# A change to a kernel

A Trainium2 kernel in Tile for eight cores. Each change is traced through the code before it is run; then its result is given, and at the end why.

## The inputs

From the reference program:

~~~python
kernel_name = 'mk_macaron_d1_jaxref_r8_1d2403'
_drawn_inputs = setup_float32
def setup_float32(seed: int=0):
    np.random.seed(seed)
    _w = jnp.asarray
    def _L0_attn_setup():
        import jax, jax.numpy as jnp
        import numpy as np
        FP32_EPS = 1.1920929e-07
        def rms_norm(x):
            return x * jax.lax.rsqrt(jnp.mean(x * x, axis=-1, keepdims=True) + FP32_EPS)
        key = jax.random.key(0)
        k1, k2, k3, k4 = jax.random.split(key, 4)
        n_embd, n_qkv = (128, 128)
        B, T = (4, 1024)
        def casted_init(k, out_f, in_f):
            s = 3.0 ** 0.5 * in_f ** (-0.5)
            return jax.random.uniform(k, (out_f, in_f), jnp.float32, -s, s)
        return {'x': jax.random.normal(k1, (B, T, n_embd), jnp.float32), 'w_qkv': casted_init(k2, 3 * n_qkv, n_embd), 'w_swiglu': casted_init(k3, 2 * n_embd, n_qkv), 'w_out': casted_init(k4, n_embd, n_embd)}
    _L0_attn_in = _L0_attn_setup()
    def _L0_ffn_setup():
        import jax, jax.numpy as jnp
        import numpy as np
        B, S, D, F, E, NS, K = (2, 128, 128, 512, 8, 8, 2)
        FS = F // NS
        key = jax.random.key(0)
        ks = jax.random.split(key, 8)
        scale = 0.02
        return {'hidden_states': jax.random.normal(ks[0], (B, S, D), jnp.float32), 'gate_W': jax.random.normal(ks[1], (E, D), jnp.float32) * scale, 'w1_e': jax.random.normal(ks[2], (E, D, F), jnp.float32) * scale, 'w3_e': jax.random.normal(ks[3], (E, D, F), jnp.float32) * scale, 'w2_e': jax.random.normal(ks[4], (E, F, D), jnp.float32) * scale, 'w1_s': jax.random.normal(ks[5], (NS, D, FS), jnp.float32) * scale, 'w3_s': jax.random.normal(ks[6], (NS, D, FS), jnp.float32) * scale, 'w2_s': jax.random.normal(ks[7], (NS, FS, D), jnp.float32) * scale}
    _L0_ffn_in = _L0_ffn_setup()
    _d = {'L0_attn_x': _L0_attn_in['x'], 'L0_attn_w_qkv': _L0_attn_in['w_qkv'], 'L0_attn_w_swiglu': _L0_attn_in['w_swiglu'], 'L0_attn_w_out': _L0_attn_in['w_out'], 'L0_ffn_gate_W': _L0_ffn_in['gate_W'], 'L0_ffn_w1_e': _L0_ffn_in['w1_e'], 'L0_ffn_w3_e': _L0_ffn_in['w3_e'], 'L0_ffn_w2_e': _L0_ffn_in['w2_e'], 'L0_ffn_w1_s': _L0_ffn_in['w1_s'], 'L0_ffn_w3_s': _L0_ffn_in['w3_s'], 'L0_ffn_w2_s': _L0_ffn_in['w2_s']}
    _x0 = _d['L0_attn_x']
    _d['L0_attn_x'] = jax.random.normal(jax.random.fold_in(jax.random.key(0), 1), (16, 256, 128), dtype=_x0.dtype)
    del _x0
    return _d
def setup_float32(seed=0):
    import zlib
    import numpy as np
    out = dict(_drawn_inputs(seed))
    spreads = {}
    factors = {'L0_attn_w_qkv': 5.879,
     'L0_attn_w_swiglu': 5.195,
     'L0_attn_w_out': 5.105,
     'L0_ffn_gate_W': 8.0,
     'L0_ffn_w1_e': 8.0,
     'L0_ffn_w3_e': 8.0,
     'L0_ffn_w2_e': 8.0,
     'L0_ffn_w1_s': 8.0,
     'L0_ffn_w3_s': 8.0,
     'L0_ffn_w2_s': 8.0}
    for name, (base, spread) in spreads.items():
        noise = np.random.default_rng([zlib.crc32(name.encode()), seed]).standard_normal(out[name].shape)
        drawn = base * np.exp(spread * noise) if base else spread * noise
        out[name] = jnp.asarray(drawn.astype(out[name].dtype))
    for name, factor in factors.items():
        out[name] = (out[name] * factor).astype(out[name].dtype)
    return out
def setup_inputs():
    return {k: jnp.asarray(v).astype(jnp.bfloat16) for k, v in setup_float32(0).items()}
~~~

## The kernel

This version passes the check below. Lines that stand in the diff are not repeated here, as marked.

~~~python
import math
from concourse import mybir
F32 = mybir.dt.float32
BF16 = mybir.dt.bfloat16
ACT = mybir.ActivationFunctionType
ALU = mybir.AluOpType
# ... lines 7 to 12 stand in the diff
    nc = tc.nc
    x_in = ins["L0_attn_x"]
# ... lines 15 to 26 stand in the diff
        nc.sync.dma_start(out=xb[:, 0:1], in_=xv[:, 0:1])
        gw_r = cp.tile([8, 128], BF16, name="gw_r")
        nc.sync.dma_start(out=gw_r[:], in_=ins["L0_ffn_gate_W"][:, :])
        w1s = cp.tile([128, 8, 64], BF16, name="w1s")
        w3s = cp.tile([128, 8, 64], BF16, name="w3s")
        w2s = cp.tile([128, 4, 128], BF16, name="w2s")
        nc.sync.dma_start(out=w1s[:], in_=ins["L0_ffn_w1_s"].rearrange("n d f -> d n f"))
        nc.sync.dma_start(out=w3s[:], in_=ins["L0_ffn_w3_s"].rearrange("n d f -> d n f"))
        nc.sync.dma_start(out=xb[:, 1:4], in_=xv[:, 1:4])
        nc.sync.dma_start(out=w2s[:], in_=ins["L0_ffn_w2_s"].rearrange("n f d -> (n f) d").rearrange("(p c) d -> p c d", c=4))
        w1g, w3g, w2g = {}, {}, {}
        wdram = (ins["L0_ffn_w1_e"], ins["L0_ffn_w3_e"], ins["L0_ffn_w2_e"])
        watt_r = cp.tile([128, 6, 128], BF16, name="watt_r")
        for e in range(8):
            t1 = cp.tile([128, 512], BF16, name=f"w1_{e}")
            t3 = cp.tile([128, 512], BF16, name=f"w3_{e}")
            t2 = cp.tile([128, 4, 128], BF16, name=f"w2_{e}")
            nc.sync.dma_start(out=t1[:], in_=wdram[0][e])
            nc.sync.dma_start(out=t3[:], in_=wdram[1][e])
            nc.sync.dma_start(out=t2[:], in_=wdram[2][e].rearrange("(p c) d -> p c d", c=4))
            w1g[e], w3g[e], w2g[e] = t1, t3, t2
        nc.sync.dma_start(out=watt_r[:, 0:3], in_=ins["L0_attn_w_qkv"].rearrange("(c p) d -> p c d", p=128))
        nc.sync.dma_start(out=watt_r[:, 3:5], in_=ins["L0_attn_w_swiglu"].rearrange("(c p) d -> p c d", p=128))
        nc.sync.dma_start(out=watt_r[:, 5], in_=ins["L0_attn_w_out"][:, :])
        ident = cp.tile([128, 128], BF16, name="ident")
        triu = cp.tile([128, 128], BF16, name="triu")
        ones = cp.tile([128, 128], BF16, name="ones")
        nc.vector.memset(ones[:], 1.0)
        nc.gpsimd.affine_select(out=ident[:], in_=ones[:], pattern=[[-1, 128]], compare_op=ALU.is_equal, fill=0.0, base=0, channel_multiplier=1)
        negh = cp.tile([128, 2], F32, name="negh")
        nc.vector.memset(negh[:], -0.5)
        neg1 = cp.tile([128, 8], F32, name="neg1")
        nc.vector.memset(neg1[:], -1.0)
        qkeps = cp.tile([128, 2], F32, name="qkeps")
        nc.vector.memset(qkeps[:, 0:1], 4.0 * EPS2)
        nc.vector.memset(qkeps[:, 1:2], 16.0 * EPS2)
        nc.gpsimd.affine_select(out=triu[:], in_=ones[:], pattern=[[1, 128]], compare_op=ALU.is_ge, fill=0.0, base=0, channel_multiplier=-1)
        gw_ps = pm.tile([128, 8], BF16, name="m")
        nc.tensor.transpose(gw_ps[:], gw_r[:], ident[:8, :8])
# ... lines 66 to 267 stand in the diff
~~~

## The check

Each version is built for the chip and then run in the instruction-level simulator with its race detector on. The run must end, and the outputs must be finite and agree with the reference within bounds. A version can fail by a data race, a semaphore race, a deadlock, NaN or inf, wrong values, a read of memory that it has not written, or a refusal by the build. The simulator fills memory that was never written with NaN and refuses most reads of bytes that still belong to an earlier tile. Tile gives a tile its slot at its first write; tiles of one tag take their slots in the order in which the code first writes them, while other ready work may be reordered; a deadlock over slots is found when the kernel is built.

## Change 1, to the kernel above

~~~diff
--- before.py
+++ after.py
@@ -7,6 +7,69 @@
 EPS = 1e-5
 EPS2 = 1.1920929e-07
 NCH = 4
+NB = {"h": 2, "u": 2, "acc": 1, "m": 3}
+OFF = (3, 6)
+PE, AC, DV, PL = "PE", "Activation", "DVE", "Pool"
+SEND = {PE: 0.21, AC: 0.17, DV: 0.18, PL: 0.10, "DMA": 0.0}
+class Op:
+    __slots__ = ("eng", "dur", "fn", "deps", "prio", "alloc", "frees", "end", "pending", "ready", "users", "at")
+class Sched:
+    def __init__(self):
+        self.ops = []
+    def add(self, eng, dur, fn, deps=(), prio=0.0, alloc=None, frees=(), at=0.0):
+        op = Op()
+        op.eng, op.dur, op.fn, op.prio = eng, dur, fn, (prio, len(self.ops))
+        op.deps = [d for d in deps if d is not None]
+        op.alloc, op.frees, op.end, op.users, op.at = alloc, list(frees), None, [], at
+        op.ready = at
+        op.pending = len(op.deps)
+        for d in op.deps:
+            d.users.append(op)
+        self.ops.append(op)
+        return op
+    def run(self):
+        free = {k: [0.0] * n for k, n in NB.items()}
+        clock = {PE: 0.0, AC: 0.0, DV: 0.0, PL: 0.0}
+        pool = {e: [o for o in self.ops if o.eng == e and o.pending == 0] for e in clock}
+        order = []
+        left = len(self.ops)
+        while left:
+            best = None
+            for e, ops in pool.items():
+                t = clock[e]
+                for o in ops:
+                    s = max(t, o.ready)
+                    if o.alloc:
+                        if not free[o.alloc]:
+                            continue
+                        s = max(s, min(free[o.alloc]))
+                    key = (s, o.prio)
+                    if best is None or key < best[0]:
+                        best = (key, o, s)
+            assert best is not None, "no operation can start"
+            _, o, s = best
+            pool[o.eng].remove(o)
+            o.end = s + o.dur
+            clock[o.eng] = o.end
+            if o.alloc:
+                free[o.alloc].remove(min(free[o.alloc]))
+            for k in o.frees:
+                free[k].append(o.end + SEND[o.eng])
+            for u in o.users:
+                lag = SEND[o.eng] if (o.eng != PE or u.eng != PE) else 0.0
+                if o.eng == u.eng and o.eng in (AC, DV):
+                    lag = 0.13
+                if u.eng == PL and o.eng != PL:
+                    lag += 0.05
+                u.ready = max(u.ready, o.end + lag)
+                u.pending -= 1
+                if u.pending == 0:
+                    pool[u.eng].append(u)
+            order.append((s, len(order), o))
+            left -= 1
+        for _, _, o in order:
+            o.fn()
+        return max(clock.values())
 def input_shard_spec():
     return {"L0_attn_x": (("core_a", "core_b", "hbm"), None, None)}
 def kernel(tc, ins, outs):
@@ -15,12 +78,12 @@
     out = outs[0]
     with (
         tc.sbuf_pool(name="const", bufs=1) as cp,
-        tc.sbuf_pool(name="work", bufs=4) as wp,
-        tc.sbuf_pool(name="hot", bufs=4) as hp,
-        tc.psum_pool(name="psh", bufs=2) as ph,
-        tc.psum_pool(name="psu", bufs=3) as pu,
-        tc.psum_pool(name="psa", bufs=1) as pa,
-        tc.psum_pool(name="psm", bufs=2) as pm,
+        tc.sbuf_pool(name="work", bufs=8) as wp,
+        tc.sbuf_pool(name="hot", bufs=20) as hp,
+        tc.psum_pool(name="psh", bufs=NB["h"]) as ph,
+        tc.psum_pool(name="psu", bufs=NB["u"]) as pu,
+        tc.psum_pool(name="psa", bufs=NB["acc"]) as pa,
+        tc.psum_pool(name="psm", bufs=NB["m"]) as pm,
     ):
         xb = cp.tile([128, NCH, 128], BF16, name="xb")
         xv = x_in.rearrange("s (j p) d -> p (s j) d", p=128)
@@ -66,202 +129,313 @@
         gwT = cp.tile([128, 8], BF16, name="gwT")
         nc.vector.tensor_copy(gwT[:], gw_ps[:])
         nc.vector.tensor_scalar(out=w2s[:], in0=w2s[:], scalar1=0.03125, scalar2=None, op0=ALU.mult)
-        def stats(x, extra):
-            st = wp.tile([128, 6], F32, name="st")
-            mv = wp.tile([128, 2], F32, name="mv")
-            nc.vector.bn_stats(st[:], x)
-            nc.vector.bn_aggr(mv[:], st[:])
+        S = Sched()
+        T = {}
+        def tl(pool, shape, dt, name):
+            return pool.tile(shape, dt, name=name)
+        def vop(eng, dur, key, pool, shape, dt, emit, deps, prio, tag=None, **kw):
+            def fn():
+                if key is not None:
+                    T[key] = pool.tile(shape, dt, name=tag or key)
+                emit()
+            return S.add(eng, dur, fn, deps, prio, **kw)
+        def stats(k, x, extra, prio, deps):
             n = 2 if extra else 1
-            ve = wp.tile([128, 2], F32, name="ve")
-            nc.vector.tensor_scalar(out=ve[:, 0:1], in0=mv[:, 1:2], scalar1=EPS, scalar2=None, op0=ALU.add)
-            if extra:
-                nc.vector.tensor_scalar(out=ve[:, 1:2], in0=mv[:, 1:2], scalar1=1.0 + EPS2, scalar2=EPS2 * EPS, op0=ALU.mult, op1=ALU.add)
-            rs = wp.tile([128, 2], F32, name="rs")
-            nc.gpsimd.tensor_tensor(out=rs[:, 0:n], in0=ve[:, 0:n], in1=negh[:, 0:n], op=ALU.pow)
-            return mv, rs
-        def transposed(src, name, pool):
-            ps = pm.tile([128, 128], BF16, name="m")
-            nc.tensor.transpose(ps[:], src, ident[:])
-            sb = pool.tile([128, 128], BF16, name=name)
-            nc.scalar.copy(out=sb[:], in_=ps[:])
-            return sb
-        def prep(x, tag):
-            mv, rs = stats(x, False)
-            xn = wp.tile([128, 128], BF16, name="xn")
-            nc.vector.tensor_scalar(out=xn[:], in0=x, scalar1=mv[:, 0:1], scalar2=rs[:, 0:1], op0=ALU.subtract, op1=ALU.mult)
-            xnT = transposed(xn[:], f"xnT{tag}", cp)
-            lg = pm.tile([128, 8], F32, name="m")
-            nc.tensor.matmul(lg[:], lhsT=xnT[:], rhs=gwT[:], start=True, stop=True)
-            mx = wp.tile([128, 8], F32, name="mx")
-            nc.vector.max(out=mx[:], in_=lg[:])
-            z = wp.tile([128, 8], F32, name="z")
-            nc.vector.tensor_scalar(out=z[:], in0=lg[:], scalar1=mx[:, 0:1], scalar2=-0.5, op0=ALU.subtract, op1=ALU.mult)
-            t = wp.tile([128, 8], F32, name="t")
-            nc.scalar.activation(out=t[:], in_=z[:], func=ACT.Tanh)
-            a = wp.tile([128, 8], F32, name="a")
-            nc.vector.tensor_scalar(out=a[:], in0=t[:], scalar1=1.0, scalar2=None, op0=ALU.add)
-            r = wp.tile([128, 8], F32, name="r")
-            nc.vector.reciprocal(r[:], a[:])
-            ex = wp.tile([128, 8], F32, name="ex")
-            sm = wp.tile([128, 1], F32, name="sm")
-            nc.vector.scalar_tensor_tensor(out=ex[:], in0=r[:], scalar=2.0, in1=neg1[:], op0=ALU.mult, op1=ALU.add, accum_out=sm[:])
-            rsm = wp.tile([128, 1], F32, name="rsm")
-            nc.vector.reciprocal(rsm[:], sm[:])
-            g0 = wp.tile([128, 8], F32, name="g0")
-            nc.vector.scalar_tensor_tensor(out=g0[:], in0=lg[:], scalar=mx[:, 1:2], in1=ex[:], op0=ALU.is_ge, op1=ALU.mult)
-            gt = wp.tile([128, 8], BF16, name="gt")
-            nc.vector.tensor_scalar(out=gt[:], in0=g0[:], scalar1=rsm[:, 0:1], scalar2=0.25, op0=ALU.mult, op1=ALU.mult)
-            xg = cp.tile([128, 8, 128], BF16, name=f"xg{tag}")
+            def f1():
+                T[k + "st"] = wp.tile([128, 6], F32, name="st")
+                nc.vector.bn_stats(T[k + "st"][:], x())
+            o1 = S.add(DV, 0.202, f1, deps, prio)
+            def f2():
+                T[k + "mv"] = wp.tile([128, 2], F32, name="mv")
+                nc.vector.bn_aggr(T[k + "mv"][:], T[k + "st"][:])
+            o2 = S.add(DV, 0.075, f2, [o1], prio)
+            def f3():
+                mv = T[k + "mv"]
+                ve = T[k + "ve"] = wp.tile([128, 2], F32, name="ve")
+                nc.vector.tensor_scalar(out=ve[:, 0:1], in0=mv[:, 1:2], scalar1=EPS, scalar2=None, op0=ALU.add)
+                if extra:
+                    nc.vector.tensor_scalar(out=ve[:, 1:2], in0=mv[:, 1:2], scalar1=1.0 + EPS2, scalar2=EPS2 * EPS, op0=ALU.mult, op1=ALU.add)
+            o3 = S.add(DV, 0.07 * n, f3, [o2], prio)
+            def f4():
+                rs = T[k + "rs"] = wp.tile([128, 2], F32, name="rs")
+                nc.gpsimd.tensor_tensor(out=rs[:, 0:n], in0=T[k + "ve"][:, 0:n], in1=negh[:, 0:n], op=ALU.pow)
+            return S.add(PL, 0.345 + 0.16 * n, f4, [o3], prio)
+        def transposed(k, src, prio, deps):
+            def f1():
+                T[k + "ps"] = pm.tile([128, 128], BF16, name="m")
+                nc.tensor.transpose(T[k + "ps"][:], src(), ident[:])
+            o1 = S.add(PE, 0.066, f1, deps, prio, alloc="m")
+            def f2():
+                T[k] = cp.tile([128, 128], BF16, name=k)
+                nc.scalar.copy(out=T[k][:], in_=T[k + "ps"][:])
+            return S.add(AC, 0.158, f2, [o1], prio, frees=["m"])
+        def prep(k, x, prio, deps):
+            o = stats(k, x, False, prio, deps)
+            def f():
+                T[k + "xn"] = wp.tile([128, 128], BF16, name="xn")
+                nc.vector.tensor_scalar(out=T[k + "xn"][:], in0=x(), scalar1=T[k + "mv"][:, 0:1], scalar2=T[k + "rs"][:, 0:1], op0=ALU.subtract, op1=ALU.mult)
+            oxn = S.add(DV, 0.256, f, [o], prio)
+            oT = transposed(k + "xnT", lambda: T[k + "xn"][:], prio, [oxn])
+            def f():
+                T[k + "lg"] = pm.tile([128, 8], F32, name="m")
+                nc.tensor.matmul(T[k + "lg"][:], lhsT=T[k + "xnT"][:], rhs=gwT[:], start=True, stop=True)
+            o = S.add(PE, 0.03, f, [oT], prio, alloc="m")
+            def f():
+                lg = T[k + "lg"]
+                mx = T[k + "mx"] = wp.tile([128, 8], F32, name="mx")
+                nc.vector.max(out=mx[:], in_=lg[:])
+                z = T[k + "z"] = wp.tile([128, 8], F32, name="z")
+                nc.vector.tensor_scalar(out=z[:], in0=lg[:], scalar1=mx[:, 0:1], scalar2=-0.5, op0=ALU.subtract, op1=ALU.mult)
+                mk = T[k + "mk"] = wp.tile([128, 8], F32, name="mk")
+                nc.vector.tensor_scalar(out=mk[:], in0=lg[:], scalar1=mx[:, 1:2], scalar2=0.25, op0=ALU.is_ge, op1=ALU.mult)
+            o = S.add(DV, 0.5, f, [o], prio, frees=["m"])
+            def f():
+                t = T[k + "t"] = wp.tile([128, 8], F32, name="t")
+                nc.scalar.activation(out=t[:], in_=T[k + "z"][:], func=ACT.Tanh)
+            o = S.add(AC, 0.1, f, [o], prio)
+            def f():
+                a = wp.tile([128, 8], F32, name="a")
+                nc.vector.tensor_scalar(out=a[:], in0=T[k + "t"][:], scalar1=1.0, scalar2=None, op0=ALU.add)
+                r = wp.tile([128, 8], F32, name="r")
+                nc.vector.reciprocal(r[:], a[:])
+                ex = wp.tile([128, 8], F32, name="ex")
+                sm = wp.tile([128, 1], F32, name="sm")
+                nc.vector.scalar_tensor_tensor(out=ex[:], in0=r[:], scalar=2.0, in1=neg1[:], op0=ALU.mult, op1=ALU.add, accum_out=sm[:])
+                rsm = wp.tile([128, 1], F32, name="rsm")
+                nc.vector.reciprocal(rsm[:], sm[:])
+                gt = T[k + "gt"] = wp.tile([128, 8], BF16, name="gt")
+                nc.vector.scalar_tensor_tensor(out=gt[:], in0=ex[:], scalar=rsm[:, 0:1], in1=T[k + "mk"][:], op0=ALU.mult, op1=ALU.mult)
+            o = S.add(DV, 1.0, f, [o], prio)
+            xo_ = []
             for eg in range(2):
-                dg = wp.tile([128, 4, 128], BF16, name="dg")
-                nc.gpsimd.tensor_tensor(
-                    out=dg[:],
-                    in0=ident[:].unsqueeze(1).broadcast_to([128, 4, 128]),
-                    in1=gt[:, eg * 4:eg * 4 + 4].unsqueeze(2).broadcast_to([128, 4, 128]),
-                    op=ALU.mult)
-                xg_ps = pm.tile([128, 4, 128], F32, name="m")
-                nc.tensor.matmul(xg_ps[:], lhsT=xn[:], rhs=dg[:], start=True, stop=True)
-                nc.scalar.copy(out=xg[:, eg * 4:eg * 4 + 4], in_=xg_ps[:])
-            return xnT, xg
+                def f(eg=eg):
+                    if eg == 0:
+                        T[k + "xg"] = cp.tile([128, 8, 128], BF16, name=k + "xg")
+                    dg = T[k + f"dg{eg}"] = wp.tile([128, 4, 128], BF16, name="dg")
+                    nc.gpsimd.tensor_tensor(
+                        out=dg[:],
+                        in0=ident[:].unsqueeze(1).broadcast_to([128, 4, 128]),
+                        in1=T[k + "gt"][:, eg * 4:eg * 4 + 4].unsqueeze(2).broadcast_to([128, 4, 128]),
+                        op=ALU.mult)
+                o1 = S.add(PL, 0.995, f, [o], prio)
+                def f(eg=eg):
+                    ps = T[k + f"xgp{eg}"] = pm.tile([128, 4, 128], F32, name="m")
+                    nc.tensor.matmul(ps[:], lhsT=T[k + "xn"][:], rhs=T[k + f"dg{eg}"][:], start=True, stop=True)
+                o2 = S.add(PE, 0.263, f, [o1], prio, alloc="m")
+                def f(eg=eg):
+                    nc.scalar.copy(out=T[k + "xg"][:, eg * 4:eg * 4 + 4], in_=T[k + f"xgp{eg}"][:])
+                xo_.append(S.add(AC, 0.478, f, [o2], prio, frees=["m"]))
+            return oT, xo_
         w1sf = w1s[:].rearrange("p n f -> p (n f)")
         w3sf = w3s[:].rearrange("p n f -> p (n f)")
-        class Stream:
-            pend = []
-        def second(item):
-            g, w2, acc, first, last, fin = item
-            for c in range(4):
-                nc.tensor.matmul(acc[:], lhsT=g[:, c], rhs=w2[:, c], start=first and c == 0, stop=last and c == 3)
-            if fin is not None:
-                fin(acc)
-        def ffn(xnT, xg, fin):
-            acc = None
-            for e in [-1] + list(range(8)):
+        st = {"step": 0, "prevS": None}
+        def ffn(k, oT, oxg, wat):
+            ostart = None
+            for b in range(9):
+                e = b - 1
+                p = 1000.0 + st["step"]
+                st["step"] += 1
                 if e < 0:
-                    w1, w3, w2, mv3 = w1sf, w3sf, w2s, xnT[:]
+                    w1, w3, w2 = w1sf, w3sf, w2s
                 else:
-                    w1, w3, w2, mv3 = w1g[e][:], w3g[e][:], w2g[e], xg[:, e]
+                    w1, w3, w2 = w1g[e][:], w3g[e][:], w2g[e]
                 w1 = w1.rearrange("p (q c) -> p c q", c=4)
                 w3 = w3.rearrange("p (q c) -> p c q", c=4)
-                h = ph.tile([128, 4, 128], F32, name="h")
-                u = pu.tile([128, 4, 128], F32, name="u")
-                for c in range(4):
-                    nc.tensor.matmul(h[:, c], lhsT=w1[:, c], rhs=xnT[:], start=True, stop=True)
-                for c in range(4):
-                    nc.tensor.matmul(u[:, c], lhsT=w3[:, c], rhs=mv3, start=True, stop=True)
-                sg = hp.tile([128, 4, 128], BF16, name="sg")
-                nc.scalar.activation(out=sg[:], in_=h[:], func=ACT.Silu)
-                g = hp.tile([128, 4, 128], BF16, name="g")
-                nc.vector.tensor_tensor(out=g[:], in0=sg[:], in1=u[:], op=ALU.mult)
-                Stream.pend.append([g, w2, acc, e < 0, e == 7, fin if e == 7 else None])
-                if len(Stream.pend) > 2:
-                    it = Stream.pend[0]
-                    if it[3]:
-                        it[2] = pa.tile([128, 128], F32, name="acc")
-                        Stream.acc = it[2]
-                    it[2] = Stream.acc
-                    second(Stream.pend.pop(0))
-        def flush():
-            while Stream.pend:
-                it = Stream.pend.pop(0)
-                it[2] = Stream.acc
-                second(it)
+                kk = f"{k}_{b}"
+                at = wat[b]
+                def f(kk=kk, w1=w1):
+                    h = T[kk + "h"] = ph.tile([128, 4, 128], F32, name="h")
+                    for c in range(4):
+                        nc.tensor.matmul(h[:, c], lhsT=w1[:, c], rhs=T[k + "xnT"][:], start=True, stop=True)
+                oh = S.add(PE, 0.263, f, [oT], p, alloc="h", at=at)
+                def f(kk=kk, w3=w3, e=e):
+                    u = T[kk + "u"] = pu.tile([128, 4, 128], F32, name="u")
+                    mv3 = T[k + "xnT"][:] if e < 0 else T[k + "xg"][:, e]
+                    for c in range(4):
+                        nc.tensor.matmul(u[:, c], lhsT=w3[:, c], rhs=mv3, start=True, stop=True)
+                ou = S.add(PE, 0.263, f, [oT, oh, None if e < 0 else oxg[e // 4]], p, alloc="u", at=at + 0.4)
+                def f(kk=kk):
+                    sg = T[kk + "sg"] = hp.tile([128, 4, 128], BF16, name="sg")
+                    nc.scalar.activation(out=sg[:], in_=T[kk + "h"][:], func=ACT.Silu)
+                osg = S.add(AC, 0.478, f, [oh], p, frees=["h"])
+                if b in OFF:
+                    def f(kk=kk):
+                        uc = T[kk + "uc"] = hp.tile([128, 4, 128], BF16, name="uc")
+                        nc.scalar.copy(out=uc[:], in_=T[kk + "u"][:])
+                    ouc = S.add(AC, 0.478, f, [ou], p, frees=["u"])
+                    def f(kk=kk):
+                        g = T[kk + "g"] = hp.tile([128, 4, 128], BF16, name="g")
+                        nc.gpsimd.tensor_tensor(out=g[:], in0=T[kk + "sg"][:], in1=T[kk + "uc"][:], op=ALU.mult)
+                    og = S.add(PL, 0.98, f, [osg, ouc], p)
+                else:
+                    def f(kk=kk):
+                        g = T[kk + "g"] = hp.tile([128, 4, 128], BF16, name="g")
+                        nc.vector.tensor_tensor(out=g[:], in0=T[kk + "sg"][:], in1=T[kk + "u"][:], op=ALU.mult)
+                    og = S.add(DV, 0.602, f, [osg, ou], p, frees=["u"])
+                def f(kk=kk, w2=w2, b=b):
+                    if b == 0:
+                        T[k + "acc"] = pa.tile([128, 128], F32, name="acc")
+                    for c in range(4):
+                        nc.tensor.matmul(T[k + "acc"][:], lhsT=T[kk + "g"][:, c], rhs=w2[:, c], start=b == 0 and c == 0, stop=b == 8 and c == 3)
+                st["prevS"] = S.add(PE, 0.263, f, [og, st["prevS"]], p, alloc="acc" if b == 0 else None, at=at + 0.8)
+            return st["prevS"]
         watt = cp.tile([128, 6, 128], BF16, name="watt")
-        def load_watt():
-            wps = pm.tile([128, 6, 128], BF16, name="m")
-            for i in range(6):
-                nc.tensor.transpose(wps[:, i], watt_r[:, i], ident[:])
-            nc.vector.tensor_copy(watt[:], wps[:])
+        def load_watt(at):
+            def f():
+                wps = T["wps"] = pm.tile([128, 6, 128], BF16, name="m")
+                for i in range(6):
+                    nc.tensor.transpose(wps[:, i], watt_r[:, i], ident[:])
+            o = S.add(PE, 0.4, f, [], 50.0, alloc="m", at=at)
+            def f():
+                nc.scalar.copy(out=watt[:], in_=T["wps"][:])
+            return S.add(AC, 0.7, f, [o], 50.0, frees=["m"])
         wqkvT = watt[:, 0:3].rearrange("p a b -> p (a b)")
-        wkvs = {}
-        def attn(x1, ch):
-            mv, rs = stats(x1, True)
-            hr = wp.tile([128, 128], BF16, name="hr")
-            nc.vector.tensor_scalar(out=hr[:], in0=x1, scalar1=mv[:, 0:1], scalar2=rs[:, 1:2], op0=ALU.subtract, op1=ALU.mult)
-            r1 = wp.tile([128, 1], F32, name="r1")
-            nc.gpsimd.tensor_scalar(out=r1[:], in0=rs[:, 0:1], scalar1=1.0, scalar2=None, op0=ALU.add)
-            mr = wp.tile([128, 1], F32, name="mr")
-            nc.gpsimd.tensor_tensor(out=mr[:], in0=mv[:, 0:1], in1=rs[:, 0:1], op=ALU.mult)
-            xl = wp.tile([128, 128], F32, name="xl")
-            nc.gpsimd.tensor_scalar(out=xl[:], in0=x1, scalar1=r1[:, 0:1], scalar2=mr[:, 0:1], op0=ALU.mult, op1=ALU.subtract)
-            hrT = transposed(hr[:], "hrT", wp)
-            ss = wp.tile([128, 2], F32, name="ss")
-            junk = wp.tile([128, 128], BF16, name="junk")
-            qkv = pm.tile([128, 3, 128], F32, name="m")
-            nc.tensor.matmul(qkv[:], lhsT=hrT[:], rhs=wqkvT, start=True, stop=True)
-            for i in range(2):
-                nc.scalar.activation(out=junk[:], in_=qkv[:, i], func=ACT.Square, scale=(2.0, 4.0)[i] / math.sqrt(128.0), accum_out=ss[:, i:i + 1])
-            se = wp.tile([128, 2], F32, name="se")
-            nc.vector.tensor_tensor(out=se[:], in0=ss[:], in1=qkeps[:], op=ALU.add)
-            rr = wp.tile([128, 2], F32, name="rr")
-            nc.gpsimd.tensor_tensor(out=rr[:], in0=se[:], in1=negh[:], op=ALU.pow)
-            tq = wp.tile([128, 128], F32, name="tq")
-            tk = wp.tile([128, 128], F32, name="tk")
-            nc.scalar.activation(out=tk[:], in_=qkv[:, 1], func=ACT.Tanh, scale=rr[:, 1:2])
-            nc.scalar.activation(out=tq[:], in_=qkv[:, 0], func=ACT.Tanh, scale=rr[:, 0:1])
-            a = wp.tile([128, 128], F32, name="ea")
-            nc.vector.tensor_scalar(out=a[:], in0=tk[:], scalar1=-1.0, scalar2=1.0, op0=ALU.mult, op1=ALU.add)
-            r = wp.tile([128, 128], F32, name="er")
-            nc.vector.reciprocal(r[:], a[:])
-            s = wp.tile([128, 128], F32, name="es")
-            nc.vector.scalar_tensor_tensor(out=s[:], in0=tk[:], scalar=1.0, in1=r[:], op0=ALU.add, op1=ALU.mult)
-            wkv = cp.tile([128, 2, 128], BF16, name=f"wkv{ch}")
-            nc.vector.tensor_tensor(out=wkv[:, 0], in0=s[:], in1=s[:], op=ALU.mult)
-            nc.vector.tensor_tensor(out=wkv[:, 1], in0=wkv[:, 0], in1=qkv[:, 2], op=ALU.mult)
-            wkvs[ch] = wkv
-            c_ps = pm.tile([128, 2, 128], F32, name="m")
-            if ch % 2:
-                nc.tensor.matmul(c_ps[:], lhsT=ones[:], rhs=wkvs[ch - 1][:], start=True, stop=False)
-            nc.tensor.matmul(c_ps[:], lhsT=triu[:], rhs=wkv[:], start=ch % 2 == 0, stop=True)
-            d = wp.tile([128, 128], F32, name="d")
-            nc.vector.tensor_scalar(out=d[:], in0=c_ps[:, 0], scalar1=1e-6, scalar2=None, op0=ALU.add)
-            rd = wp.tile([128, 128], F32, name="rd")
-            nc.vector.reciprocal(rd[:], d[:])
-            zz = wp.tile([128, 128], F32, name="zz")
-            nc.vector.scalar_tensor_tensor(out=zz[:], in0=tq[:], scalar=1.0, in1=rd[:], op0=ALU.add, op1=ALU.mult)
-            y = wp.tile([128, 128], BF16, name="y")
-            nc.vector.scalar_tensor_tensor(out=y[:], in0=zz[:], scalar=0.5, in1=c_ps[:, 1], op0=ALU.mult, op1=ALU.mult)
-            yT = transposed(y[:], "yT", wp)
-            uv = pm.tile([128, 2, 128], F32, name="m")
-            for i in range(2):
-                nc.tensor.matmul(uv[:, i], lhsT=watt[:, 3 + i], rhs=yT[:], start=True, stop=True)
-            sg = wp.tile([128, 128], BF16, name="sgA")
-            nc.scalar.activation(out=sg[:], in_=uv[:, 1], func=ACT.Silu)
-            p = wp.tile([128, 128], BF16, name="pA")
-            nc.vector.tensor_tensor(out=p[:], in0=sg[:], in1=uv[:, 0], op=ALU.mult)
-            o_ps = pm.tile([128, 128], F32, name="m")
-            nc.tensor.matmul(o_ps[:], lhsT=p[:], rhs=watt[:, 5], start=True, stop=True)
-            x2 = cp.tile([128, 128], F32, name=f"x2_{ch}")
-            nc.vector.tensor_tensor(out=x2[:], in0=xl[:], in1=o_ps[:], op=ALU.add)
-            return x2
-        x2s, pr, pr2 = {}, {}, {}
+        owkv = {}
+        def attn(k, ch, prio, ox1, ow):
+            x1 = lambda: T[k + "x1"][:]
+            o = stats(k + "A", x1, True, prio, [ox1])
+            def f():
+                hr = T[k + "hr"] = wp.tile([128, 128], BF16, name="hr")
+                nc.vector.tensor_scalar(out=hr[:], in0=x1(), scalar1=T[k + "Amv"][:, 0:1], scalar2=T[k + "Ars"][:, 1:2], op0=ALU.subtract, op1=ALU.mult)
+            ohr = S.add(DV, 0.256, f, [o], prio)
+            def f():
+                rs, mv = T[k + "Ars"], T[k + "Amv"]
+                r1 = wp.tile([128, 1], F32, name="r1")
+                nc.gpsimd.tensor_scalar(out=r1[:], in0=rs[:, 0:1], scalar1=1.0, scalar2=None, op0=ALU.add)
+                mr = wp.tile([128, 1], F32, name="mr")
+                nc.gpsimd.tensor_tensor(out=mr[:], in0=mv[:, 0:1], in1=rs[:, 0:1], op=ALU.mult)
+                xl = T[k + "xl"] = wp.tile([128, 128], F32, name="xl")
+                nc.gpsimd.tensor_scalar(out=xl[:], in0=x1(), scalar1=r1[:, 0:1], scalar2=mr[:, 0:1], op0=ALU.mult, op1=ALU.subtract)
+            oxl = S.add(PL, 1.2, f, [o], prio + 0.9)
+            ohT = transposed(k + "hrT", lambda: T[k + "hr"][:], prio, [ohr])
+            def f():
+                q = T[k + "qkv"] = pm.tile([128, 3, 128], F32, name="m")
+                nc.tensor.matmul(q[:], lhsT=T[k + "hrT"][:], rhs=wqkvT, start=True, stop=True)
+            oq = S.add(PE, 0.2, f, [ohT, ow], prio, alloc="m")
+            def f():
+                ss = T[k + "ss"] = wp.tile([128, 2], F32, name="ss")
+                junk = wp.tile([128, 128], BF16, name="junk")
+                for i in range(2):
+                    nc.scalar.activation(out=junk[:], in_=T[k + "qkv"][:, i], func=ACT.Square, scale=(2.0, 4.0)[i] / math.sqrt(128.0), accum_out=ss[:, i:i + 1])
+            o = S.add(AC, 0.5, f, [oq], prio)
+            def f():
+                v = T[k + "v"] = wp.tile([128, 128], BF16, name="v")
+                nc.scalar.copy(out=v[:], in_=T[k + "qkv"][:, 2])
+            ov_ = S.add(AC, 0.158, f, [oq], prio + 0.5)
+            def f():
+                se = T[k + "se"] = wp.tile([128, 2], F32, name="se")
+                nc.vector.tensor_tensor(out=se[:], in0=T[k + "ss"][:], in1=qkeps[:], op=ALU.add)
+            o = S.add(DV, 0.073, f, [o], prio)
+            def f():
+                rr = T[k + "rr"] = wp.tile([128, 2], F32, name="rr")
+                nc.gpsimd.tensor_tensor(out=rr[:], in0=T[k + "se"][:], in1=negh[:], op=ALU.pow)
+            o = S.add(PL, 0.665, f, [o], prio)
+            def f():
+                tk = T[k + "tk"] = wp.tile([128, 128], F32, name="tk")
+                nc.scalar.activation(out=tk[:], in_=T[k + "qkv"][:, 1], func=ACT.Tanh, scale=T[k + "rr"][:, 1:2])
+            otk = S.add(AC, 0.251, f, [o], prio)
+            def f():
+                tq = T[k + "tq"] = wp.tile([128, 128], F32, name="tq")
+                nc.scalar.activation(out=tq[:], in_=T[k + "qkv"][:, 0], func=ACT.Tanh, scale=T[k + "rr"][:, 0:1])
+            otq = S.add(AC, 0.251, f, [o, ov_], prio, frees=["m"])
+            def f():
+                a = T[k + "ea"] = wp.tile([128, 128], F32, name="ea")
+                nc.vector.tensor_scalar(out=a[:], in0=T[k + "tk"][:], scalar1=-1.0, scalar2=1.0, op0=ALU.mult, op1=ALU.add)
+            o = S.add(DV, 0.135, f, [otk], prio)
+            def f():
+                r = T[k + "er"] = wp.tile([128, 128], F32, name="er")
+                nc.vector.reciprocal(r[:], T[k + "ea"][:])
+            o = S.add(DV, 0.869, f, [o], prio)
+            def f():
+                s = T[k + "es"] = wp.tile([128, 128], F32, name="es")
+                nc.vector.scalar_tensor_tensor(out=s[:], in0=T[k + "tk"][:], scalar=1.0, in1=T[k + "er"][:], op0=ALU.add, op1=ALU.mult)
+            o = S.add(DV, 0.202, f, [o], prio)
+            def f():
+                wkv = T[f"wkv{ch}"] = cp.tile([128, 2, 128], BF16, name=f"wkv{ch}")
+                s = T[k + "es"]
+                nc.vector.tensor_tensor(out=wkv[:, 0], in0=s[:], in1=s[:], op=ALU.mult)
+            o = S.add(DV, 0.202, f, [o], prio)
+            def f():
+                wkv = T[f"wkv{ch}"]
+                nc.vector.tensor_tensor(out=wkv[:, 1], in0=wkv[:, 0], in1=T[k + "v"][:], op=ALU.mult)
+            o = S.add(DV, 0.14, f, [o, ov_], prio)
+            owkv[ch] = o
+            def f():
+                c_ps = T[k + "c"] = pm.tile([128, 2, 128], F32, name="m")
+                if ch % 2:
+                    nc.tensor.matmul(c_ps[:], lhsT=ones[:], rhs=T[f"wkv{ch - 1}"][:], start=True, stop=False)
+                nc.tensor.matmul(c_ps[:], lhsT=triu[:], rhs=T[f"wkv{ch}"][:], start=ch % 2 == 0, stop=True)
+            oc = S.add(PE, 0.262 if ch % 2 else 0.131, f, [o, owkv[ch - 1] if ch % 2 else None], prio, alloc="m")
+            def f():
+                d = T[k + "d"] = wp.tile([128, 128], F32, name="d")
+                nc.vector.tensor_scalar(out=d[:], in0=T[k + "c"][:, 0], scalar1=1e-6, scalar2=None, op0=ALU.add)
+            o = S.add(DV, 0.198, f, [oc], prio)
+            def f():
+                rd = T[k + "rd"] = wp.tile([128, 128], F32, name="rd")
+                nc.vector.reciprocal(rd[:], T[k + "d"][:])
+            o = S.add(DV, 0.869, f, [o], prio)
+            def f():
+                zz = T[k + "zz"] = wp.tile([128, 128], F32, name="zz")
+                nc.vector.scalar_tensor_tensor(out=zz[:], in0=T[k + "tq"][:], scalar=1.0, in1=T[k + "rd"][:], op0=ALU.add, op1=ALU.mult)
+            o = S.add(DV, 0.202, f, [o, otq], prio)
+            def f():
+                y = T[k + "y"] = wp.tile([128, 128], BF16, name="y")
+                nc.vector.scalar_tensor_tensor(out=y[:], in0=T[k + "zz"][:], scalar=0.5, in1=T[k + "c"][:, 1], op0=ALU.mult, op1=ALU.mult)
+            o = S.add(DV, 0.202, f, [o], prio, frees=["m"])
+            o = transposed(k + "yT", lambda: T[k + "y"][:], prio, [o])
+            def f():
+                uv = T[k + "uv"] = pm.tile([128, 2, 128], F32, name="m")
+                for i in (1, 0):
+                    nc.tensor.matmul(uv[:, i], lhsT=watt[:, 3 + i], rhs=T[k + "yT"][:], start=True, stop=True)
+            ouv = S.add(PE, 0.131, f, [o], prio, alloc="m")
+            def f():
+                sg = T[k + "sgA"] = wp.tile([128, 128], BF16, name="sgA")
+                nc.scalar.activation(out=sg[:], in_=T[k + "uv"][:, 1], func=ACT.Silu)
+            o = S.add(AC, 0.158, f, [ouv], prio)
+            def f():
+                p = T[k + "pA"] = wp.tile([128, 128], BF16, name="pA")
+                nc.vector.tensor_tensor(out=p[:], in0=T[k + "sgA"][:], in1=T[k + "uv"][:, 0], op=ALU.mult)
+            o = S.add(DV, 0.202, f, [o], prio, frees=["m"])
+            def f():
+                ps = T[k + "o"] = pm.tile([128, 128], F32, name="m")
+                nc.tensor.matmul(ps[:], lhsT=T[k + "pA"][:], rhs=watt[:, 5], start=True, stop=True)
+            o = S.add(PE, 0.066, f, [o], prio, alloc="m")
+            def f():
+                x2 = T[k + "x2"] = cp.tile([128, 128], F32, name=k + "x2")
+                nc.vector.tensor_tensor(out=x2[:], in0=T[k + "xl"][:], in1=T[k + "o"][:], op=ALU.add)
+            return S.add(DV, 0.202, f, [o, oxl], prio, frees=["m"])
+        LOAD0 = 2.9
+        wat1 = [LOAD0 + 1.3] + [LOAD0 + 1.6 + 1.13 * (e + 1) for e in range(8)]
+        wat0 = [0.0] * 9
+        pr, o2 = {}, {}
         for ch in range(NCH):
-            pr[ch] = prep(xb[:, ch], f"a{ch}")
-        load_watt()
-        def fin1(ch):
-            def f(acc):
-                x1 = wp.tile([128, 128], F32, name="x1")
-                nc.vector.tensor_tensor(out=x1[:], in0=xb[:, ch], in1=acc[:], op=ALU.add)
-                x2s[ch] = attn(x1[:], ch)
-                pr2[ch] = prep(x2s[ch][:], f"b{ch}")
-            return f
+            pr[ch] = prep(f"a{ch}", lambda ch=ch: xb[:, ch], float(ch) if ch == 0 else 100.0 + ch, [S.add(DV, 0.01, lambda: None, [], 0.0, at=2.0 if ch == 0 else 4.0)])
+        ow = load_watt(LOAD0 + 11.5)
         for ch in range(NCH):
-            ffn(*pr[ch], fin1(ch))
-        flush()
+            oS = ffn(f"a{ch}", *pr[ch], wat1)
+            k = f"c{ch}"
+            def f(ch=ch, k=k):
+                x1 = T[k + "x1"] = wp.tile([128, 128], F32, name="x1")
+                nc.vector.tensor_tensor(out=x1[:], in0=xb[:, ch], in1=T[f"a{ch}acc"][:], op=ALU.add)
+            ox1 = S.add(DV, 0.202, f, [oS], 10.0, frees=["acc"])
+            ox2 = attn(k, ch, 20.0 + ch, ox1, ow)
+            o2[ch] = (ox2, prep(f"b{ch}", lambda k=k: T[k + "x2"][:], 20.0 + ch, [ox2]))
         xo = cp.tile([128, NCH, 128], BF16, name="xo")
-        every = [cp.tile([128, 8, 256], BF16, name=f"ev{s}") for s in range(2)]
-        def fin2(ch):
-            def f(acc):
-                nc.vector.tensor_tensor(out=xo[:, ch], in0=x2s[ch][:], in1=acc[:], op=ALU.add)
-            return f
+        every = [cp.tile([128, 8, 128], BF16, name=f"ev{s}") for s in range(NCH)]
+        incs = []
+        ov = out.rearrange("(r s) (j p) d -> s j p r d", s=2, j=2)
         for ch in range(NCH):
-            ffn(*pr2[ch], fin2(ch))
-        flush()
-        with tc.collective(replica_groups=[list(range(8))], shared_outs=[every[0][:], every[1][:]], sems=2) as cc:
-            for s in range(2):
-                cc.remote_dma_broadcast_einops(every[s][:], xo[:, 2 * s:2 * s + 2].rearrange("p j d -> p (j d)"), remote_sem=cc.sems[s], repeat="R p f -> S p R f")
-            for s in range(2):
-                cc.wait_inc(cc.sems[s], 16, acquire=[every[s][:]])
-        ov = out.rearrange("(r s) (j p) d -> s j p r d", s=2, j=2)
-        for s in range(2):
-            for j in range(2):
-                nc.sync.dma_start(out=ov[s, j], in_=every[s][:, :, j * 128:(j + 1) * 128])
+            oS = ffn(f"b{ch}", *o2[ch][1], wat0)
+            def f(ch=ch):
+                nc.vector.tensor_tensor(out=xo[:, ch], in0=T[f"c{ch}x2"][:], in1=T[f"b{ch}acc"][:], op=ALU.add)
+            oxo = S.add(DV, 0.202, f, [oS], 10.0, frees=["acc"])
+            def f(ch=ch):
+                cc = T["cc"]
+                cc.remote_dma_broadcast_einops(every[ch][:], xo[:, ch], remote_sem=cc.sems[ch], repeat="R p f -> S p R f")
+                cc.wait_inc(cc.sems[ch], 16, acquire=[every[ch][:]])
+                nc.sync.dma_start(out=ov[ch // 2, ch % 2], in_=every[ch][:])
+            S.add(PL, 0.1, f, [oxo], 10.0)
+        with tc.collective(replica_groups=[list(range(8))], shared_outs=[e[:] for e in every], sems=NCH) as cc:
+            T["cc"] = cc
+            with tc.manual_schedule(engines={mybir.EngineType.PE, mybir.EngineType.Activation, mybir.EngineType.DVE, mybir.EngineType.Pool}):
+                print("estimated", S.run())
~~~

### Trace

1. The hunks in order.
 - Hunk 1 adds `NB`, `OFF`, `SEND`, `Op` and `Sched`, a Python list scheduler that picks an emission order.
 - Hunk 2 sets PSUM h 2, u 2, acc 1, m 3, `wp` to 8 and `hp` to 20.
 - Hunk 3a turns stats, transposes, prep, ffn, watt load and attention into closures keyed in `T`. It adds tiles `mk`, `v`, `uc`, moves `hrT`/`yT` to `cp`, and sends blocks 3 and 6 through ScalarE and GpSimd.
 - Hunk 3b makes four `every` tiles, four semaphores, and puts broadcast, wait and output DMA in a Pool op per chunk. All of it is emitted under `tc.manual_schedule`.

2. PSUM space: 2+2+1+3 = 8 banks. The largest m tile is `[128, 4, 128]` F32, 2048 bytes; `wps` is 6×128×2 = 1536. Each fits one bank, and `gw_ps` shares tag m.

3. SBUF bytes per partition. `cp`: xb 1024, gw_r 256, shared weights 3072, experts 24576, watt_r 1536, three masks 768, four small 128, xnT 2048, xg 16384, watt 1536, hrT and yT 2048, wkv 2048, x2 2048, xo 1024, every 8192: 66688. `hp`: 3×20×1024 = 61440. `wp`: ten 512-byte tags 40960, seven 256-byte tags 14336, dg 8192, nineteen small tags at 32 bytes 4864. The total is 196480. The Trainium skill's SBUF page gives about 208 KiB usable, 212992, so about 16 KB remains.

4. Does a closure run before its producer has filled `T`? An op enters `pool` only when `u.pending == 0`, after each dependency was appended to `order`, and `o.fn()` runs in that order. Unlisted cases: `T[k + "xg"]` is made in the eg 0 Pool op, while the eg 1 copy depends on eg 1's dg alone. Both dg ops share one dependency, engine and priority, so the lower index goes first. Names agree: `stats(k + "A")` writes "c0Amv" and "c0Ars", which attention reads; `transposed(k + "hrT")` writes "c0hrT". Loop values `e`, `w1`, `w2`, `b`, `eg`, `ch` are bound as defaults.

5. Can PSUM slots lock under the fixed order? A tile is allotted only `if not free[o.alloc]` is false, and an entry returns when the freeing op is chosen. So in emission order at most 3 m, 2 h, 2 u and 1 acc live at once. The freeing op must be the last reader: `osg` for h, the multiply or `uc` copy for u, `y` for c (d is its ancestor), pA for uv, and the one `lg` op for logits. For qkv `frees=["m"]` sits on tq, which waits for `ov_` but not for tk. Both need rr, tk has the lower index and fewer dependencies, so tk comes first on Activation. No holder of an m bank needs a second m bank before its release. The scheduler's own assert therefore has no cycle to find.

6. `wp` is not modelled by `Sched`. Trip counts: xn has 4+4 = 8 tiles, never reused. st, mv, ve and rs have 12; number 9 reuses an a-chunk slot. It is written in attention or the second prep, behind the first FFN, and a-chunk preps precede their own FFNs. dg has 16; number 9 is a b-chunk dg, and the early a-chunk matmuls lie before it. x1 and the attention tags have 4 each. These close with their readers already emitted.

7. `hp` is the harder case: could g or sg exceed 20 outstanding? `prevS` chains second matmuls across chunks, so a1's g tiles wait for a0's last. With wat1, a0's last expert is placed at 2.9+1.6+9.04 = 13.54. From about 4.2 to 14, Activation at 0.478 per Silu makes at most about 20 sg, less eight xg copies worth 3.8, so roughly a dozen blocks, of which a0 consumes most. g stays below 20.

8. sg can lead g, since h needs only `oT` and u has two banks. DVE carries about 4 µs attention and 2 µs prep per chunk besides seven products of 0.602; Activation carries somewhat less. A rough tally over the attention period gives sg leading by ten to fifteen tiles. PE prefers lower steps, and b-chunk h waits for its xnT, which caps the lead. The 20 slots seem enough, but this is an estimate; a lead past 20 could put a Silu behind a product emitted later. It stays the open risk.

9. Accumulation: `start=b == 0 and c == 0` opens acc, the chain keeps order, and only 1 acc exists, released by x1 or xo. The PSUM page says `first_mm` clears bits across the whole bank; h, u and uv slices are each a finished single matmul, so clearing neighbours' bits loses no data. In c_ps the opening matmul covers all 256 columns.

10. Operands: the Pool product reads `sg` and `uc`, both SBUF, so GpSimd touches no PSUM. v is a bf16 ScalarE copy from PSUM to SBUF, legal. Values: `mk` is 0.25 where lg ≥ the second maximum, and gt = ex·rsm·mk equals the old g0·rsm·0.25. Rounding v and uc to bf16 is of the size already used for sg and g.

11. Collective: each chunk has its own semaphore, one broadcast and one `wait_inc(..., 16, acquire=...)`; the old constant of 16 per broadcast remains. The wait blocks Pool, with later chunks' Pool products behind it. Every core sends the same chunk before its wait, and that send reads only xo, from earlier work, so likely no ring across cores forms. `ov[ch // 2, ch % 2]` is [128, 8, 128], as is `every[ch]`. The sync DMA follows the acquire on that tile. No semaphore is reused between chunks.

12. Cross-engine hazards: manual order fixes program order only; the printed code leaves waits to the tile tracking. PE order from estimated arrival times can stall on a late weight DMA, but those DMAs wait on nothing computed.

13. Weighing: no certain fault appears. The riskiest access is the 21st sg write on Activation. It is covered by `bufs=20`, by estimate. Next comes the Pool wait amid later work, closed by the send preceding it on every core. The forecast is a pass, with a build-time slot deadlock as the main alternative.

Verdict before the run: it passes the check (chance of passing: 72 in 100).

### Result

The version passed the check.

## Why change 1 passed

A near version deadlocked:

~~~text
concourse.bass_interp.DeadlockException: Deadlock detected!
Tile sg_1503 (needed by I-1504, InstActivation from kernel.py::259) is waiting for a slot of tag 'sg' (without tag= or offset=, a tile's tag is its name) of pool 'hot' (bufs=6); all of that tag's slots are held by sg_1361, sg_1380, sg_1421, sg_1458, sg_1472, sg_1490.
Tile h_1523 (needed by I-1524, InstMatmult from kernel.py::249) is waiting for a slot of tag 'h' (without tag= or offset=, a tile's tag is its name) of pool 'psh' (bufs=2); all of that tag's slots are held by h_1492, h_1505.
If the tiles on a line above must be live at the same time, raise bufs= for their tag or give some of them another tag.
[cut]
~~~

From that version to this one:

~~~diff
--- before.py
+++ after.py
@@ -80,5 +80,5 @@
         tc.sbuf_pool(name="const", bufs=1) as cp,
         tc.sbuf_pool(name="work", bufs=8) as wp,
-        tc.sbuf_pool(name="hot", bufs=6) as hp,
+        tc.sbuf_pool(name="hot", bufs=20) as hp,
         tc.psum_pool(name="psh", bufs=NB["h"]) as ph,
         tc.psum_pool(name="psu", bufs=NB["u"]) as pu,
~~~

The place most likely to break is `tc.sbuf_pool(name="hot", bufs=20)`. Under `tc.manual_schedule` each of the four engines keeps the order in which `S.run()` emits the closures. `Sched` counts slots only for tags in `NB`: h, u, acc and m. Silu is added with `frees=["h"]` and no `alloc`, so the plan never holds an `sg` back, while Tile still needs a slot for every `sg`.

The near version differs only in `bufs=6`, and its run shows the result. `sg_1503` finds all six slots held, from `sg_1361` to `sg_1490`, so I-1504 cannot issue. ScalarE work emitted behind it cannot pass. The h banks are then held by `h_1492` and `h_1505`, so `h_1523` waits on PE. Likely the multiply that would release an old `sg` needs work fixed behind one of those two; the cut message does not print that pair.

With 20 slots the build finds no cycle. The PSUM tags make no cycle by themselves in either version, because `if not free[o.alloc]` makes the emission order respect their banks; in the near version `h` appears in the message beside the shortage of `sg` slots. The deciding rule comes from the message and the code: slots go out in emission order, so the fixed order may not need more live tiles than `bufs`. No run with a number between 6 and 20 is shown, so the smallest sufficient one stays open.

On a chip. No chip run of this version is shown, and a pass in the simulator leaves that open.

The trace in hindsight. Step 8 decided it: it saw `sg` running ahead of its multiplies with only `bufs=20` as cover, but closed on "A rough tally". The result settles that 20 suffice; the near run shows 6 do not, and the peak lead is printed nowhere. Step 7's bound on g is likewise an estimate.

Step 11 is false: "The wait blocks Pool, with later chunks' Pool products behind it." By default `cc.wait_inc` executes nothing and holds no engine; this core's later accesses to `every[ch]`, here the output DMA, wait for the count of 16. Step 13 repeats it as "the Pool wait amid later work". The recounted totals, 196480 bytes and 8 PSUM banks, hold.

To carry over. When a change fixes engine order with its own scheduler, list which pool tags that scheduler counts; for each uncounted tag, compare the emitted order's largest number of live tiles with `bufs`.
